# Gated linear attention multiplied by SiLU of a top-2 expert mixture

A Trainium2 kernel in raw Bass, and a series of changes to it. Each change is traced through the code, then its result is given.

Each block is 512 tokens, held as four tiles of 128 partitions, and `phases` runs a software pipeline in which one full trip works on five blocks at once, `at(2)` down to `at(-2)`, over eight steps e. In a trip, `at(2)` is normalised and transposed, `at(1)` is projected and routed, `at(0)` goes through the expert up projections, `at(-1)` through the linear-attention state, and `at(-2)` through the output product and the store. The tensor engine shares one PSUM bank, `misc_ps`, among the transposes, projections, decay sums and output projection, and keeps `state_ps`, four `h_ps` and two `y_ps` banks for the rest. The scalar, vector and gpsimd engines each run their own list of steps, and the sync engine moves data to and from HBM. Order between engines comes only from counted semaphores, whose wait values in the pipeline are mostly computed from the block number.

## The inputs

The reference program's inputs, by name, type and shape:

~~~text
L0_attn_inputs: float32 [32, 256, 128]
L0_attn_Wq: float32 [128, 64]
L0_attn_Wk: float32 [128, 64]
L0_attn_Wg1: float32 [128, 16]
L0_attn_Wg2: float32 [16, 64]
L0_attn_Wv: float32 [128, 128]
L0_attn_Wg: float32 [128, 128]
L0_attn_bg: float32 [128]
L0_attn_Wo: float32 [128, 128]
L0_ffn_router_w: float32 [8, 128]
L0_ffn_w1: float32 [8, 128, 256]
L0_ffn_w2: float32 [8, 256, 128]
~~~

## The kernel

This version passes the check below.

~~~python
from contextlib import ExitStack
import concourse.bass as bass
from concourse import mybir
ALU = mybir.AluOpType
ACT = mybir.ActivationFunctionType
AX_X = mybir.AxisListType.X
F32 = mybir.dt.float32
F16 = mybir.dt.float16
U32 = mybir.dt.uint32
P = 128
TILES = 4
TOK = TILES * P
HEADS, DK, DV = 16, 4, 8
KW = HEADS * DK
SW = HEADS * DK * DV
EXPERTS = 8
FH = 2
GATE_NORM = 16.0
EPS = 1e-5
CQ, CK, CG, CR, CV, CO, CW = 0, 64, 128, 192, 200, 328, 456
def gla_moe_kernel(nc, x, Wq, Wk, Wg1, Wg2, Wv, Wg, bg, Wo, router_w, w1, w2, out):
    blocks = x.shape[0] * x.shape[1] // TOK
    assert blocks % 2 == 0 and blocks >= 8
    xb = x.rearrange("(n s) (c p) d -> n p (s c) d", s=2, p=P)
    ob = out.rearrange("(n s) (c p) d -> n p (s c) d", s=2, p=P)
    with ExitStack() as ctx:
        def sb(name, shape, dt=F32):
            return ctx.enter_context(nc.sbuf_tensor(name, shape, dt))
        def sem(name):
            return ctx.enter_context(nc.semaphore(name))
        def ps(name):
            return ctx.enter_context(nc.psum_tensor(name, [P, 512], F32))
        h_ps = [ps(f"h_ps{i}") for i in range(4)]
        y_ps = [ps(f"y_ps{i}") for i in range(2)]
        state_ps = ps("state_ps")
        misc_ps = ps("misc_ps")
        wall = sb("wall", [P, CW])
        wall_hi, wall_lo = sb("wall_hi", [P, CW], F16), sb("wall_lo", [P, CW], F16)
        w1_raw, w2_raw = sb("w1_raw", [P, EXPERTS, 256]), sb("w2_raw", [P, EXPERTS, FH, P])
        w1_hi, w1_lo = sb("w1_hi", [P, EXPERTS, 256], F16), sb("w1_lo", [P, EXPERTS, 256], F16)
        w2_hi, w2_lo = sb("w2_hi", [P, EXPERTS, FH, P], F16), sb("w2_lo", [P, EXPERTS, FH, P], F16)
        wo = sb("wo", [P, P])
        wg1_in, wg2_in, router_in = sb("wg1_in", [P, 16]), sb("wg2_in", [16, KW]), sb("router_in", [EXPERTS, P])
        wg1_t = sb("wg1_t", [16, P])
        vmean = sb("vmean", [P, HEADS])
        bg_row, ones_row, bias = sb("bg_row", [1, P]), sb("ones_row", [1, P]), sb("bias", [P, P])
        ident, tri, first_half = sb("ident", [P, P]), sb("tri", [P, P]), sb("first_half", [P, P])
        second_half, last_row, decay_sum = sb("second_half", [P, P]), sb("last_row", [P, P]), sb("decay_sum", [P, P])
        expert_no = sb("expert_no", [P, TILES, EXPERTS])
        minus_half = sb("minus_half", [P, TILES * HEADS])
        x_in = [sb(f"x_in{i}", [P, TILES, P]) for i in range(2)]
        x_res = [sb(f"x_res{i}", [P, TILES, P]) for i in range(2)]
        y_out = [sb(f"y_out{i}", [P, TILES, P]) for i in range(2)]
        acc = [sb(f"acc{i}", [P, TILES, P]) for i in range(2)]
        attn = [sb(f"attn{i}", [P, TOK]) for i in range(2)]
        xt_hi = [sb(f"xt_hi{i}", [P, TOK], F16) for i in range(2)]
        xt_lo = [sb(f"xt_lo{i}", [P, TOK], F16) for i in range(2)]
        proj = [sb(f"proj{i}", [P, TILES, CW]) for i in range(2)]
        q_dec, k_dec, carry_dec = sb("q_dec", [P, TILES, KW]), sb("k_dec", [P, TILES, KW]), sb("carry_dec", [P, 2, KW])
        mix = [sb(f"mix{i}", [P, TILES, EXPERTS]) for i in range(2)]
        stats, moments = sb("stats", [P, TILES, 6]), sb("moments", [P, TILES, 2])
        var_eps, rstd = sb("var_eps", [P, TILES]), sb("rstd", [P, TILES])
        xn = sb("xn", [P, TILES, P])
        kg_neg, kg_exp, kg_ln, log_g = (sb(n, [P, TILES, KW]) for n in ("kg_neg", "kg_exp", "kg_ln", "log_g"))
        e_pos, e_neg = sb("e_pos", [P, TILES, KW]), sb("e_neg", [P, TILES, KW])
        top, top_no = sb("top", [P, TILES, 8]), sb("top_no", [P, TILES, 8], U32)
        top_nof, gap, gap_t = sb("top_nof", [P, TILES, 8]), sb("gap", [P, TILES]), sb("gap_t", [P, TILES])
        p1, p2 = sb("p1", [P, TILES]), sb("p2", [P, TILES])
        pick1, pick2 = sb("pick1", [P, TILES, EXPERTS]), sb("pick2", [P, TILES, EXPERTS])
        kv = [sb(f"kv{i}", [P, SW]) for i in range(4)]
        carry = [sb(f"carry{i}", [P, SW]) for i in range(2)]
        qs = [sb(f"qs{i}", [P, SW]) for i in range(2)]
        o, o_sq = sb("o", [P, TILES, P]), sb("o_sq", [P, TILES, P])
        o_var, o_r = sb("o_var", [P, TILES * HEADS]), sb("o_r", [P, TILES * HEADS])
        o_ve, o_ln = sb("o_ve", [P, TILES * HEADS]), sb("o_ln", [P, TILES * HEADS])
        gate_in, gate_t, gate = (sb(n, [P, TILES, P]) for n in ("gate_in", "gate_t", "gate"))
        o_n, go = sb("o_n", [P, TILES, P]), sb("go", [P, TILES, P])
        go_t = sb("go_t", [P, TOK])
        sil_t, fin1, fin2 = (sb(n, [P, TOK]) for n in ("sil_t", "fin1", "fin2"))
        h_act = [[sb(f"h_act{i}{f}", [P, TOK]) for f in range(FH)] for i in range(2)]
        h_hi = [[sb(f"h_hi{i}{f}", [P, TOK], F16) for f in range(FH)] for i in range(4)]
        h_lo = [[sb(f"h_lo{i}{f}", [P, TOK], F16) for f in range(FH)] for i in range(4)]
        w_small, w_moe, consts, ones_made = sem("w_small"), sem("w_moe"), sem("consts"), sem("ones_made")
        wprep, wprep_pe, split_done = sem("wprep"), sem("wprep_pe"), sem("split_done")
        dve_past = sem("dve_past")
        x_loaded = [sem(f"x_loaded{i}") for i in range(2)]
        res_loaded = [sem(f"res_loaded{i}") for i in range(2)]
        stored = [sem(f"stored{i}") for i in range(2)]
        ln_step, rstd_done, xn_done = sem("ln_step"), sem("rstd_done"), sem("xn_done")
        xt_turned, xt_hi_done, xt_lo_done = sem("xt_turned"), sem("xt_hi_done"), sem("xt_lo_done")
        proj_done, proj_copied = sem("proj_done"), sem("proj_copied")
        router_step, gap_done, gap_t_done, mix_done = sem("router_step"), sem("gap_done"), sem("gap_t_done"), sem("mix_done")
        kg_neg_done, kg_exp_done, kg_ln_done, log_g_done = (
            sem("kg_neg_done"), sem("kg_exp_done"), sem("kg_ln_done"), sem("log_g_done"))
        decay_done, e_done, q_done, k_done = sem("decay_done"), sem("e_done"), sem("q_done"), sem("k_done")
        kv_done, state_done, carry_done = sem("kv_done"), sem("state_done"), sem("carry_done")
        qs_done, o_done, o_sq_done, o_var_done, o_ve_done, o_ln_done, o_r_done = (
            sem("qs_done"), sem("o_done"), sem("o_sq_done"), sem("o_var_done"), sem("o_ve_done"), sem("o_ln_done"),
            sem("o_r_done"))
        gate_in_done, gate_t_done, gate_done, o_n_done, go_done = (
            sem("gate_in_done"), sem("gate_t_done"), sem("gate_done"), sem("o_n_done"), sem("go_done"))
        go_turned, go_t_done, wo_done, attn_done = sem("go_turned"), sem("go_t_done"), sem("wo_done"), sem("attn_done")
        up_done, gelu_done = sem("up_done"), sem("gelu_done")
        lo_done = [sem(f"lo_done{f}") for f in range(FH)]
        down_done, added = sem("down_done"), sem("added")
        sil_done, fin1_done, fin2_done, out_done = sem("sil_done"), sem("fin1_done"), sem("fin2_done"), sem("out_done")
        STATE_SLOTS = (0, 2, 4, 5)
        def wait(eng, s, value):
            if not isinstance(value, int) or value > 0:
                eng.wait_ge(s, value)
        def phases(eng, phase):
            def run(pair, k, least, most):
                def at(d):
                    i = k + d
                    return (2 * pair + i, pair + i // 2, i % 2) if least <= d <= most else None
                phase(at)
            run(0, -2, 2, 2)
            run(0, -1, 1, 2)
            run(0, 0, 0, 2)
            run(0, 1, -1, 2)
            run(0, 2, -2, 2)
            with eng.Fori(1, blocks // 2 - 2) as pair:
                run(pair, 1, -2, 2)
                run(pair, 2, -2, 2)
            run(0, blocks - 3, -2, 2)
            run(0, blocks - 2, -2, 1)
            run(0, blocks - 1, -2, 0)
            run(0, blocks, -2, -1)
            run(0, blocks + 1, -2, -2)
        block = ctx.enter_context(nc.Block())
        @block.sync
        def _(sp):
            sp.dma_start(x_in[0][:, :, :], xb[0]).then_inc(x_loaded[0], 16)
            for dst, src in ((wall[:, CQ:CQ + KW], Wq), (wall[:, CK:CK + KW], Wk), (wall[:, CV:CV + P], Wv),
                             (wall[:, CO:CO + P], Wg), (wg1_in[:, :], Wg1), (wg2_in[:, :], Wg2),
                             (router_in[:, :], router_w), (wo[:, :], Wo),
                             (bg_row[:, :], bg.rearrange("(a n) -> a n", a=1))):
                sp.dma_start(dst, src).then_inc(w_small, 16)
            sp.dma_start(w1_raw[:, :, :], w1.rearrange("e d f -> d e f")).then_inc(w_moe, 16)
            sp.dma_start(w2_raw[:, :, :, :], w2.rearrange("e (h p) d -> p e h d", p=P)).then_inc(w_moe, 16)
            def phase(at):
                if at(2) and not (isinstance(at(2)[0], int) and at(2)[0] == 0):
                    n, half, par = at(2)
                    wait(sp, xn_done, n - 1)
                    sp.dma_start(x_in[par][:, :, :], xb[n]).then_inc(x_loaded[par], 16)
                if at(-1):
                    m, mh, mp = at(-1)
                    wait(sp, out_done, m - 1)
                    sp.dma_start(x_res[mp][:, :, :], xb[m]).then_inc(res_loaded[mp], 16)
                if at(-2):
                    b, bh, bp = at(-2)
                    wait(sp, out_done, b + 1)
                    sp.dma_start(ob[b], y_out[bp][:, :, :]).then_inc(stored[bp], 16)
            phases(sp, phase)
            sp.wait_ge(stored[0], 16 * (blocks // 2))
            sp.wait_ge(stored[1], 16 * (blocks // 2))
        @block.gpsimd
        def _(pool):
            pool.memset(ones_row[:, :], 1.0).then_inc(ones_made, 1)
            made = 0
            for m, v in ((ident, 0.0), (tri, 1.0), (first_half, 1.0), (second_half, 1.0), (last_row, 1.0),
                         (carry[0], 0.0), (carry[1], 0.0), (minus_half, -0.5)):
                pool.memset(m[:, :], v).then_inc(consts, 1)
                made += 1
            for e in range(EXPERTS):
                pool.memset(expert_no[:, :, e:e + 1], float(e)).then_inc(consts, 1)
                made += 1
            pool.wait_ge(consts, made)
            for m, op, base, rows, cols, fill in (
                    (ident, ALU.not_equal, 0, 1, -1, 1.0),
                    (tri, ALU.is_ge, 0, -1, 1, 0.0),
                    (first_half, ALU.is_ge, P // 2 - 1, -1, 0, 0.0),
                    (second_half, ALU.is_ge, -(P // 2), 1, 0, 0.0),
                    (last_row, ALU.is_ge, 1 - P, 1, 0, 0.0)):
                pool.affine_select(out=m[:, :], in_=m[:, :], compare_op=op, fill=fill, base=base,
                                   pattern=[[cols, P]], channel_multiplier=rows).then_inc(consts, 1)
            def outer(b, bp, j):
                if j == 0:
                    wait(pool, k_done, b + 1)
                    wait(pool, state_done, 4 * b)
                kk = k_dec[:, j, :].rearrange("p (h k a) -> p h k a", h=HEADS, a=1).broadcast_to([P, HEADS, DK, DV])
                vv = proj[bp][:, j, CV:CV + P].rearrange("p (h a v) -> p h a v", h=HEADS, a=1).broadcast_to([P, HEADS, DK, DV])
                pool.tensor_tensor(kv[j][:, :].rearrange("p (h k v) -> p h k v", h=HEADS, k=DK), kk, vv,
                                   ALU.mult).then_inc(kv_done, 1)
            def low(b, e):
                h = h_act[e % 2][1]
                wait(pool, down_done, 8 * b + e - 3)
                wait(pool, gelu_done, 16 * b + 2 * e + 2)
                pool.tensor_tensor(h_lo[e % 4][1][:, :], h[:, :], h_hi[e % 4][1][:, :],
                                   ALU.subtract).then_inc(lo_done[1], 1)
            def phase(at):
                for e in range(EXPERTS):
                    if at(2) and e == 4:
                        n, half, par = at(2)
                        wait(pool, ln_step, 3 * n + 3)
                        wait(pool, xn_done, n)
                        pool.tensor_tensor(rstd[:, :], var_eps[:, :], minus_half[:, 0:TILES],
                                           ALU.pow).then_inc(rstd_done, 1)
                    if at(0):
                        low(at(0)[0], e)
                    if at(-1) and e < 2:
                        m, mh, mp = at(-1)
                        outer(m, mp, 2 + e)
                    if at(-2) and e == 2:
                        m2, _, bp = at(-2)
                        wait(pool, attn_done, m2 + 1)
                        wait(pool, added, 8 * m2 + 8)
                        wait(pool, fin2_done, m2)
                        pool.tensor_tensor(fin1[:, :], acc[bp][:, :, :].rearrange("p t d -> p (t d)"), attn[bp][:, :],
                                           ALU.mult).then_inc(fin1_done, 1)
                    if at(0) and e == 4:
                        b, bh, bp = at(0)
                        wait(pool, gate_done, b)
                        pool.tensor_tensor(gate_in[:, :, :], proj[bp][:, :, CO:CO + P],
                                           bias[:, :].rearrange("p (a n) -> p a n", a=1).broadcast_to([P, TILES, P]),
                                           ALU.add).then_inc(gate_in_done, 1)
                    if at(0) and e == 6:
                        b, bh, bp = at(0)
                        wait(pool, e_done, 3 * b + 3)
                        wait(pool, qs_done, 4 * b)
                        pool.tensor_tensor(k_dec[:, :, :], proj[bp][:, :, CK:CK + KW], e_neg[:, :, :],
                                           ALU.mult).then_inc(k_done, 1)
                        outer(b, bp, 0)
                        pool.tensor_tensor(q_dec[:, :, :], proj[bp][:, :, CQ:CQ + KW], e_pos[:, :, :],
                                           ALU.mult).then_inc(q_done, 1)
                    if at(0) and e == 7:
                        outer(b, bp, 1)
            phases(pool, phase)
        @block.scalar
        def _(act):
            def gelu(b, e):
                for f in range(FH):
                    wait(act, up_done, 16 * b + 2 * e + f + 1)
                    wait(act, down_done, 8 * b + e - 3)
                    wait(act, lo_done[f], 8 * b + e - 1)
                    act.activation(h_hi[e % 4][f][:, :], h_ps[e % 2 * 2 + f][:, :], ACT.Gelu)
                    act.activation(h_act[e % 2][f][:, :], h_ps[e % 2 * 2 + f][:, :], ACT.Gelu).then_inc(gelu_done, 1)
            def exponentials(m, b, n):
                act.preload_act_table_set("natural_log_exp_and_others")
                if m is not None:
                    wait(act, o_ve_done, m + 1)
                    wait(act, o_r_done, m)
                    act.activation(o_ln[:, :], o_ve[:, :], ACT.Ln).then_inc(o_ln_done, 1)
                if n is not None:
                    wait(act, kg_neg_done, n + 1)
                    wait(act, kg_ln_done, n)
                    act.activation(kg_exp[:, :, :], kg_neg[:, :, :], ACT.Exp).then_inc(kg_exp_done, 1)
                if b is not None:
                    wait(act, decay_done, b + 1)
                    wait(act, q_done, b)
                    wait(act, carry_done, 2 * b)
                    dec = misc_ps[:, 0:TILES * KW].rearrange("p (t k) -> p t k", t=TILES)
                    act.activation(e_neg[:, :, :], dec, ACT.Exp, scale=-1.0 / GATE_NORM).then_inc(e_done, 1)
                    act.activation(e_pos[:, :, :], dec, ACT.Exp, scale=1.0 / GATE_NORM).then_inc(e_done, 1)
                    act.activation(carry_dec[:, :, :],
                                   misc_ps[:, TILES * KW:(TILES + 2) * KW].rearrange("p (s k) -> p s k", s=2),
                                   ACT.Exp, scale=1.0 / GATE_NORM).then_inc(e_done, 1)
                if m is not None:
                    wait(act, o_ln_done, m + 1)
                    wait(act, o_n_done, m)
                    act.activation(o_r[:, :], o_ln[:, :], ACT.Exp, scale=-0.5).then_inc(o_r_done, 1)
                if n is not None:
                    wait(act, kg_exp_done, n + 1)
                    wait(act, log_g_done, n)
                    act.activation(kg_ln[:, :, :], kg_exp[:, :, :], ACT.Ln, bias=1.0).then_inc(kg_ln_done, 1)
            def phase(at):
                for e in range(EXPERTS):
                    if at(-1) and e == 6:
                        m = at(-1)[0]
                        wait(act, o_done, 4 * m + 4)
                        wait(act, o_var_done, m)
                        act.activation(o_sq[:, :, :], o[:, :, :], ACT.Square).then_inc(o_sq_done, 1)
                    if at(0):
                        b = at(0)[0]
                        gelu(b, e)
                        if e == 5:
                            wait(act, gate_in_done, b + 1)
                            wait(act, gate_done, b)
                            act.activation(gate_t[:, :, :], gate_in[:, :, :], ACT.Tanh, scale=0.5).then_inc(gate_t_done, 1)
                    if at(-2):
                        m2, _, bp = at(-2)
                        if e == 0:
                            wait(act, go_turned, m2 + 1)
                            wait(act, wo_done, m2)
                            act.activation(go_t[:, :], misc_ps[:, :], ACT.Copy).then_inc(go_t_done, 1)
                        if e == 1:
                            wait(act, wo_done, m2 + 1)
                            wait(act, fin1_done, m2 - 1)
                            act.activation(attn[bp][:, :], misc_ps[:, :], ACT.Copy).then_inc(attn_done, 1)
                    if at(-1):
                        m, _, mp = at(-1)
                        if e == 3:
                            wait(act, added, 8 * m + 8)
                            wait(act, fin2_done, m)
                            act.activation(sil_t[:, :], acc[mp][:, :, :].rearrange("p t d -> p (t d)"), ACT.Tanh,
                                           scale=0.5).then_inc(sil_done, 1)
                    if at(2):
                        n, half, par = at(2)
                        if e == 7:
                            wait(act, xt_turned, n + 1)
                            wait(act, up_done, 16 * (n - 1))
                            wait(act, proj_done, 4 * (n - 1))
                            act.activation(xt_hi[par][:, :], misc_ps[:, :], ACT.Copy).then_inc(xt_hi_done, 1)
                    if at(1):
                        n, half, par = at(1)
                        if e in (2, 3, 4, 5):
                            for j in (e - 2,):
                                wait(act, proj_done, 4 * n + j + 1)
                                if j == 0:
                                    wait(act, gate_in_done, n - 1)
                                    wait(act, kv_done, 4 * (n - 1))
                                    wait(act, mix_done, n - 1)
                                    wait(act, q_done, n - 1)
                                    wait(act, log_g_done, n - 1)
                                act.activation(proj[par][:, j, :], misc_ps[:, 0:CW], ACT.Copy).then_inc(proj_copied, 1)
                        if e == 7:
                            wait(act, gap_done, n + 1)
                            wait(act, router_step, 5 * n - 1)
                            act.activation(gap_t[:, :], gap[:, :], ACT.Tanh, scale=0.5).then_inc(gap_t_done, 1)
                    if e == 6:
                        exponentials(*(at(d)[0] if at(d) else None for d in (-1, 0, 1)))
            phases(act, phase)
        @block.vector
        def _(dve):
            dve.wait_ge(w_small, 16 * 9)
            dve.tensor_reduce(vmean[:, :], wall[:, CV:CV + P].rearrange("p (h v) -> p h v", v=DV), AX_X,
                              ALU.add).then_inc(wprep, 1)
            dve.tensor_scalar(wall[:, CK:CK + KW], wall[:, CK:CK + KW], DK ** -0.5, None, ALU.mult).then_inc(wprep, 1)
            dve.wait_ge(wprep_pe, 1)
            dve.tensor_copy(wg1_t[:, :], misc_ps[0:16, 0:P]).then_inc(wprep, 1)
            dve.tensor_copy(wall[:, CR:CR + EXPERTS], misc_ps[:, P:P + EXPERTS]).then_inc(wprep, 1)
            dve.tensor_copy(bias[:, :], misc_ps[:, 2 * P:3 * P]).then_inc(wprep, 1)
            dve.wait_ge(wprep, 5)
            vv = wall[:, CV:CV + P].rearrange("p (h v) -> p h v", v=DV)
            dve.scalar_tensor_tensor(out=vv, in0=vmean[:, :].rearrange("p (h a) -> p h a", a=1).broadcast_to([P, HEADS, DV]),
                                     scalar=-1.0 / DV, in1=vv, op0=ALU.mult, op1=ALU.add).then_inc(wprep, 1)
            dve.wait_ge(wprep_pe, 2)
            dve.tensor_copy(wall[:, CG:CG + KW], misc_ps[:, 3 * P:3 * P + KW]).then_inc(wprep, 1)
            dve.wait_ge(consts, 16 + 5)
            dve.tensor_tensor(decay_sum[:, :], tri[:, :], first_half[:, :], ALU.subtract).then_inc(wprep, 1)
            dve.wait_ge(wprep, 8)
            dve.tensor_copy(wall_hi[:, :], wall[:, :]).then_inc(wprep, 1)
            dve.wait_ge(wprep, 9)
            dve.tensor_tensor(wall_lo[:, :], wall[:, :], wall_hi[:, :], ALU.subtract).then_inc(split_done, 1)
            def split_moe():
                dve.wait_ge(w_moe, 32)
                dve.tensor_copy(w1_hi[:, :, :], w1_raw[:, :, :]).then_inc(wprep, 1)
                dve.tensor_copy(w2_hi[:, :, :, :], w2_raw[:, :, :, :]).then_inc(wprep, 1)
                dve.wait_ge(wprep, 11)
                dve.tensor_tensor(w1_lo[:, :, :], w1_raw[:, :, :], w1_hi[:, :, :], ALU.subtract).then_inc(split_done, 1)
                dve.tensor_tensor(w2_lo[:, :, :, :], w2_raw[:, :, :, :], w2_hi[:, :, :, :],
                                  ALU.subtract).then_inc(split_done, 1)
            def layer_norm(n, half, par):
                wait(dve, x_loaded[par], 16 * (half + 1))
                wait(dve, ln_step, 3 * n - 1)
                wait(dve, xn_done, n)
                wait(dve, rstd_done, n)
                for j in range(TILES):
                    i = dve.bn_stats(stats[:, j, :], x_in[par][:, j, :])
                i.then_inc(ln_step, 1)
                wait(dve, ln_step, 3 * n + 1)
                dve.sem_inc(dve_past, 1)
                for j in range(TILES):
                    i = dve.bn_aggr(moments[:, j, :], stats[:, j, :])
                i.then_inc(ln_step, 1)
                wait(dve, ln_step, 3 * n + 2)
                dve.tensor_scalar(var_eps[:, :], moments[:, :, 1], EPS, None, ALU.add).then_inc(ln_step, 1)
            def normalise(n, half, par):
                wait(dve, rstd_done, n + 1)
                wait(dve, xt_turned, n)
                for j in range(TILES):
                    i = dve.tensor_scalar(xn[:, j, :], x_in[par][:, j, :], moments[:, j, 0:1], rstd[:, j:j + 1],
                                          ALU.subtract, ALU.mult)
                i.then_inc(xn_done, 1)
            def x_low(n, par):
                wait(dve, xt_hi_done, n + 1)
                dve.tensor_tensor(xt_lo[par][:, :], misc_ps[:, :], xt_hi[par][:, :], ALU.subtract).then_inc(xt_lo_done, 1)
            def negative_abs(n, par):
                wait(dve, proj_copied, 4 * n + 4)
                wait(dve, kg_exp_done, n)
                kg = proj[par][:, :, CG:CG + KW]
                dve.scalar_tensor_tensor(out=kg_neg[:, :, :], in0=kg, scalar=-1.0, in1=kg, op0=ALU.mult,
                                         op1=ALU.min).then_inc(kg_neg_done, 1)
            def router(n, par):
                wait(dve, mix_done, n)
                wait(dve, gap_t_done, n)
                dve.sem_inc(dve_past, 1)
                for j in range(TILES):
                    i = dve.max(top[:, j, :], proj[par][:, j, CR:CR + EXPERTS])
                i.then_inc(router_step, 1)
                wait(dve, router_step, 5 * n + 1)
                dve.tensor_tensor(gap[:, :], top[:, :, 1], top[:, :, 0], ALU.subtract).then_inc(gap_done, 1)
                for j in range(TILES):
                    i = dve.max_index(top_no[:, j, :], top[:, j, :], proj[par][:, j, CR:CR + EXPERTS])
                i.then_inc(router_step, 1)
                wait(dve, router_step, 5 * n + 2)
                dve.tensor_copy(top_nof[:, :, :], top_no[:, :, :]).then_inc(router_step, 1)
                wait(dve, router_step, 5 * n + 3)
                for k, pick in enumerate((pick1, pick2)):
                    i = dve.tensor_tensor(pick[:, :, :], expert_no[:, :, :],
                                          top_nof[:, :, k:k + 1].broadcast_to([P, TILES, EXPERTS]), ALU.is_equal)
            def mix_weights(n, par):
                wait(dve, gap_t_done, n + 1)
                dve.tensor_scalar(p1[:, :], gap_t[:, :], -0.5, 0.5, ALU.mult, ALU.add)
                dve.tensor_scalar(p2[:, :], gap_t[:, :], 0.5, 0.5, ALU.mult, ALU.add).then_inc(router_step, 1)
                wait(dve, router_step, 5 * n + 4)
                for pick, pk in ((pick1, p1), (pick2, p2)):
                    i = dve.tensor_tensor(pick[:, :, :], pick[:, :, :],
                                          pk[:, :].rearrange("p (t a) -> p t a", a=1).broadcast_to([P, TILES, EXPERTS]), ALU.mult)
                i.then_inc(router_step, 1)
                wait(dve, router_step, 5 * n + 5)
                wait(dve, added, 8 * (n - 1))
                dve.tensor_tensor(mix[par][:, :, :], pick1[:, :, :], pick2[:, :, :], ALU.add).then_inc(mix_done, 1)
            def log_gate(n, par):
                wait(dve, kg_ln_done, n + 1)
                wait(dve, decay_done, n)
                dve.scalar_tensor_tensor(out=log_g[:, :, :], in0=proj[par][:, :, CG:CG + KW], scalar=0.0,
                                         in1=kg_ln[:, :, :], op0=ALU.min, op1=ALU.subtract).then_inc(log_g_done, 1)
            def carry_on(b, bp, s):
                wait(dve, state_done, 4 * b + 2 * s + 1)
                wait(dve, state_done, 4 * (b - 1) + 2 * s + 2)
                dd = carry_dec[96:P, s, :].rearrange("p (h k a) -> p h k a", h=HEADS, a=1).broadcast_to([P - 96, HEADS, DK, DV])
                dve.tensor_tensor(carry[s][96:P, :].rearrange("p (h k v) -> p h k v", h=HEADS, k=DK),
                                  state_ps[96:P, :].rearrange("p (h k v) -> p h k v", h=HEADS, k=DK), dd,
                                  ALU.mult).then_inc(carry_done, 1)
            def read_state(b, bp, j):
                wait(dve, o_done, 4 * b + j - 1)
                wait(dve, state_done, 4 * b + j + 1)
                wait(dve, q_done, b + 1)
                qq = q_dec[:, j, :].rearrange("p (h k a) -> p h k a", h=HEADS, a=1).broadcast_to([P, HEADS, DK, DV])
                dve.tensor_tensor(qs[j % 2][:, :].rearrange("p (h k v) -> p h k v", h=HEADS, k=DK),
                                  state_ps[:, :].rearrange("p (h k v) -> p h k v", h=HEADS, k=DK), qq,
                                  ALU.mult).then_inc(qs_done, 1)
            def sum_keys(b, bp, j):
                wait(dve, qs_done, 4 * b + j + 1)
                if j == 0:
                    wait(dve, o_n_done, b)
                dve.tensor_reduce(o[:, j, :].rearrange("p (h v) -> p h v", h=HEADS),
                                  qs[j % 2][:, :].rearrange("p (h k v) -> p h v k", h=HEADS, k=DK), AX_X,
                                  ALU.add).then_inc(o_done, 1)
            def head_var(b):
                wait(dve, o_sq_done, b + 1)
                wait(dve, o_ln_done, b)
                dve.tensor_reduce(o_var[:, :], o_sq[:, :, :].rearrange("p t (h v) -> p (t h) v", v=DV), AX_X,
                                  ALU.add).then_inc(o_var_done, 1)
                wait(dve, o_var_done, b + 1)
                dve.tensor_scalar(o_ve[:, :], o_var[:, :], 4.0 / DV, 4.0 * EPS, ALU.mult,
                                  ALU.add).then_inc(o_ve_done, 1)
            def gate_silu(b):
                wait(dve, gate_t_done, b + 1)
                wait(dve, go_done, b)
                dve.scalar_tensor_tensor(out=gate[:, :, :], in0=gate_t[:, :, :], scalar=1.0, in1=gate_in[:, :, :],
                                         op0=ALU.add, op1=ALU.mult).then_inc(gate_done, 1)
            def gated(b):
                wait(dve, o_r_done, b + 1)
                wait(dve, go_done, b)
                dve.tensor_tensor(o_n[:, :, :].rearrange("p t (h v) -> p (t h) v", v=DV),
                                  o[:, :, :].rearrange("p t (h v) -> p (t h) v", v=DV),
                                  o_r[:, :].rearrange("p (h a) -> p h a", a=1).broadcast_to([P, TILES * HEADS, DV]),
                                  ALU.mult).then_inc(o_n_done, 1)
                wait(dve, o_n_done, b + 1)
                wait(dve, gate_done, b + 1)
                wait(dve, go_turned, b)
                dve.tensor_tensor(go[:, :, :], o_n[:, :, :], gate[:, :, :], ALU.mult).then_inc(go_done, 1)
            def low(b, e):
                wait(dve, down_done, 8 * b + e - 3)
                wait(dve, gelu_done, 16 * b + 2 * e + 1)
                dve.tensor_tensor(h_lo[e % 4][0][:, :], h_act[e % 2][0][:, :], h_hi[e % 4][0][:, :],
                                  ALU.subtract).then_inc(lo_done[0], 1)
            def add_expert(b, bp, e):
                wait(dve, down_done, 8 * b + e + 1)
                if e == 0:
                    wait(dve, mix_done, b + 1)
                    wait(dve, fin1_done, b - 1)
                else:
                    wait(dve, added, 8 * b + e)
                for j in range(TILES):
                    y, w = y_ps[e % 2][:, j * P:(j + 1) * P], mix[bp][:, j, e:e + 1]
                    if e == 0:
                        i = dve.tensor_scalar(acc[bp][:, j, :], y, w, None, ALU.mult)
                    else:
                        i = dve.scalar_tensor_tensor(out=acc[bp][:, j, :], in0=y, scalar=w, in1=acc[bp][:, j, :],
                                                     op0=ALU.mult, op1=ALU.add)
                i.then_inc(added, 1)
            def finish(b, bh, bp):
                wait(dve, fin1_done, b + 1)
                wait(dve, sil_done, b + 1)
                wait(dve, out_done, b)
                dve.scalar_tensor_tensor(out=fin2[:, :], in0=sil_t[:, :], scalar=1.0, in1=fin1[:, :], op0=ALU.add,
                                         op1=ALU.mult).then_inc(fin2_done, 1)
                wait(dve, fin2_done, b + 1)
                wait(dve, res_loaded[bp], 16 * (bh + 1))
                wait(dve, stored[bp], 16 * bh)
                dve.scalar_tensor_tensor(out=y_out[bp][:, :, :].rearrange("p t d -> p (t d)"), in0=fin2[:, :],
                                         scalar=0.5, in1=x_res[bp][:, :, :].rearrange("p t d -> p (t d)"),
                                         op0=ALU.mult, op1=ALU.add).then_inc(out_done, 1)
            def phase(at):
                for e in range(EXPERTS):
                    if at(1) and e == 6:
                        negative_abs(at(1)[0], at(1)[2])
                    if at(-1) and e == 6:
                        head_var(at(-1)[0])
                    if at(0):
                        low(at(0)[0], e)
                    if at(1) and e == 0:
                        x_low(at(1)[0], at(1)[2])
                    if at(0) and e >= 4:
                        add_expert(at(0)[0], at(0)[2], e - 4)
                    if at(-1) and e < 4:
                        add_expert(at(-1)[0], at(-1)[2], EXPERTS - 4 + e)
                    if at(2) and e == 3:
                        layer_norm(*at(2))
                    if at(2) and e == 5:
                        normalise(*at(2))
                    if at(-2) and e == 2:
                        finish(*at(-2))
                    if at(-1):
                        m, mh, mp = at(-1)
                        for j, slot in enumerate(STATE_SLOTS):
                            if e == slot:
                                if j % 2 == 0:
                                    carry_on(m, mp, j // 2)
                                read_state(m, mp, j)
                                sum_keys(m, mp, j)
                        if e == 1:
                            gate_silu(m)
                        if e == 7:
                            gated(m)
                    if at(1):
                        n, half, par = at(1)
                        if e == 6:
                            router(n, par)
                        if e == 7:
                            log_gate(n, par)
                            mix_weights(n, par)
                        if e == 4 and not at(0):
                            split_moe()
            phases(dve, phase)
        @block.tensor
        def _(pe):
            pe.wait_ge(consts, 16 + 5)
            pe.wait_ge(ones_made, 1)
            pe.wait_ge(w_small, 16 * 9)
            pe.transpose(misc_ps[0:16, 0:P], wg1_in[:, :], ident[:, :])
            pe.transpose(misc_ps[:, P:P + EXPERTS], router_in[:, :], ident[0:EXPERTS, 0:EXPERTS])
            pe.matmul(misc_ps[:, 2 * P:3 * P], ones_row[:, :], bg_row[:, :], start=True, stop=True).then_inc(wprep_pe, 1)
            pe.wait_ge(wprep, 5)
            pe.matmul(misc_ps[:, 3 * P:3 * P + KW], wg1_t[:, :], wg2_in[:, :], start=True, stop=True).then_inc(wprep_pe, 1)
            pe.wait_ge(split_done, 1)
            def three(dst, a_hi, a_lo, b_hi, b_lo, start=True, stop=True):
                pe.matmul(dst, a_hi, b_hi, start=start, stop=False)
                pe.matmul(dst, a_hi, b_lo, start=False, stop=False)
                return pe.matmul(dst, a_lo, b_hi, start=False, stop=stop)
            def up(b, bp, e):
                if e == 0:
                    wait(pe, xt_lo_done, b + 1)
                    if isinstance(b, int) and b == 0:
                        pe.wait_ge(split_done, 3)
                for f in range(FH):
                    wait(pe, gelu_done, 16 * b + 2 * e + f - 3)
                    c = slice(f * P, (f + 1) * P)
                    three(h_ps[e % 2 * 2 + f][:, :], w1_hi[:, e, c], w1_lo[:, e, c], xt_hi[bp][:, :],
                          xt_lo[bp][:, :]).then_inc(up_done, 1)
            def down(b, e):
                wait(pe, lo_done[0], 8 * b + e + 1)
                wait(pe, lo_done[1], 8 * b + e + 1)
                wait(pe, added, 8 * b + e - 1)
                for j in range(TILES):
                    c = slice(j * P, (j + 1) * P)
                    for f in range(FH):
                        i = three(y_ps[e % 2][:, c], h_hi[e % 4][f][:, c], h_lo[e % 4][f][:, c], w2_hi[:, e, f, :],
                                  w2_lo[:, e, f, :], start=(f == 0), stop=(f == FH - 1))
                i.then_inc(down_done, 1)
            def project(n, par, j):
                if j == 0:
                    wait(pe, xt_lo_done, n + 1)
                    wait(pe, attn_done, n - 2)
                else:
                    wait(pe, proj_copied, 4 * n + j)
                c = slice(j * P, (j + 1) * P)
                three(misc_ps[:, 0:CW], xt_hi[par][:, c], xt_lo[par][:, c], wall_hi[:, :],
                      wall_lo[:, :]).then_inc(proj_done, 1)
            def states(b, j):
                wait(pe, kv_done, 4 * b + j + 1)
                wait(pe, qs_done, 4 * b + j)
                if j % 2 == 0:
                    pe.matmul(state_ps[:, :], tri[:, :], kv[j][:, :], start=True, stop=True).then_inc(state_done, 1)
                else:
                    wait(pe, carry_done, 2 * b + j // 2 + 1)
                    pe.matmul(state_ps[:, :], tri[:, :], kv[j][:, :], start=True, stop=False)
                    pe.matmul(state_ps[:, :], last_row[:, :], carry[j // 2][:, :], start=False,
                              stop=True).then_inc(state_done, 1)
            def decay(b, last):
                wait(pe, log_g_done, b + 1)
                if last:
                    wait(pe, attn_done, b - 1)
                else:
                    wait(pe, proj_copied, 4 * b + 8)
                pe.matmul(misc_ps[:, 0:TILES * KW], decay_sum[:, :],
                          log_g[:, :, :].rearrange("p t k -> p (t k)"), start=True, stop=True)
                dst = misc_ps[:, TILES * KW:(TILES + 2) * KW].rearrange("p (s k) -> p s k", s=2)
                pe.matmul(dst, second_half[:, :], log_g[:, 0:TILES:2, :], start=True, stop=False)
                pe.matmul(dst, first_half[:, :], log_g[:, 1:TILES:2, :], start=False,
                          stop=True).then_inc(decay_done, 1)
            def phase(at):
                for e in range(EXPERTS):
                    if at(0):
                        b = at(0)[0]
                        up(b, at(0)[2], e)
                    if at(0) and e >= 3:
                        down(b, e - 3)
                    if at(-1) and e < 3:
                        down(at(-1)[0], EXPERTS - 3 + e)
                    if at(0) and e == 6:
                        decay(b, not at(1))
                    if at(2) and e == 7:
                        n, half, par = at(2)
                        wait(pe, xn_done, n + 1)
                        wait(pe, e_done, 3 * (n - 1))
                        if isinstance(n, int) and n == 1:
                            wait(pe, proj_copied, 4)
                        for j in range(TILES):
                            i = pe.transpose(misc_ps[:, j * P:(j + 1) * P], xn[:, j, :], ident[:, :])
                        i.then_inc(xt_turned, 1)
                    if at(-2):
                        m2 = at(-2)[0]
                        if e == 0:
                            wait(pe, go_done, m2 + 1)
                            if at(1):
                                wait(pe, xt_lo_done, m2 + 4)
                            elif at(-1):
                                wait(pe, e_done, 3 * (m2 + 2))
                            else:
                                wait(pe, attn_done, m2)
                            for j in range(TILES):
                                i = pe.transpose(misc_ps[:, j * P:(j + 1) * P], go[:, j, :], ident[:, :])
                            i.then_inc(go_turned, 1)
                        if e == 1:
                            wait(pe, go_t_done, m2 + 1)
                            for j in range(TILES):
                                c = slice(j * P, (j + 1) * P)
                                i = pe.matmul(misc_ps[:, c], go_t[:, c], wo[:, :], start=True, stop=True)
                            i.then_inc(wo_done, 1)
                    if at(1) and e in (2, 3, 4, 5):
                        project(at(1)[0], at(1)[2], e - 2)
                    if at(-1) and e in STATE_SLOTS:
                        states(at(-1)[0], STATE_SLOTS.index(e))
            phases(pe, phase)
_INS = ['L0_attn_inputs', 'L0_attn_Wq', 'L0_attn_Wk', 'L0_attn_Wg1', 'L0_attn_Wg2', 'L0_attn_Wv', 'L0_attn_Wg',
        'L0_attn_bg', 'L0_attn_Wo', 'L0_ffn_router_w', 'L0_ffn_w1', 'L0_ffn_w2']
_OUTS = [((32, 256, 128), 'float32')]
def kernel(**inputs):
    import numpy as _np
    import concourse.bacc as _bacc
    from concourse import mybir as _mybir
    from concourse.bass_utils import run_bass_kernel_spmd as _run
    nc = _bacc.Bacc("TRN2", target_bir_lowering=False, num_devices=1)
    arrays, args = {}, []
    for name in _INS:
        a = _np.ascontiguousarray(inputs[name])
        arrays[f"in_{name}_dram"] = a
        args.append(nc.dram_tensor(f"in_{name}_dram", a.shape, _mybir.dt.from_np(a.dtype), kind="ExternalInput").ap())
    for i, (shape, dtype) in enumerate(_OUTS):
        dt = _mybir.dt.from_np(_np.dtype(dtype))
        args.append(nc.dram_tensor(f"out_{i}_dram", shape, dt, kind="ExternalOutput").ap())
    gla_moe_kernel(nc, *args)
    r = _run(nc, [arrays], core_ids=[0])
    got = tuple(r.results[0][f"out_{i}_dram"] for i in range(len(_OUTS)))
    return got[0]
~~~

## The check

Each version is built for the chip and then run in the instruction-level simulator with its race detector on. The run must end, and the outputs must be finite and agree with the reference within bounds. A version can fail by a data race (a PSUM bank conflict among them), a semaphore race, a deadlock, NaN or inf, wrong values, a read of memory that it has not written, or a refusal by the build. The simulator fills memory that was never written with NaN and refuses most reads of bytes that still belong to an earlier tile.

## Change 1, to the kernel above

~~~diff
--- before.py
+++ after.py
@@ -498,12 +498,8 @@
                 for e in range(EXPERTS):
                     if at(1) and e == 6:
                         negative_abs(at(1)[0], at(1)[2])
-                    if at(-1) and e == 6:
-                        head_var(at(-1)[0])
                     if at(0):
                         low(at(0)[0], e)
-                    if at(1) and e == 0:
-                        x_low(at(1)[0], at(1)[2])
                     if at(0) and e >= 4:
                         add_expert(at(0)[0], at(0)[2], e - 4)
                     if at(-1) and e < 4:
@@ -514,6 +510,17 @@
                         normalise(*at(2))
                     if at(-2) and e == 2:
                         finish(*at(-2))
+                    if at(1):
+                        n, half, par = at(1)
+                        if e == 0:
+                            x_low(n, par)
+                        if e == 6:
+                            router(n, par)
+                        if e == 7:
+                            log_gate(n, par)
+                            mix_weights(n, par)
+                        if e == 4 and not at(0):
+                            split_moe()
                     if at(-1):
                         m, mh, mp = at(-1)
                         for j, slot in enumerate(STATE_SLOTS):
~~~

The change puts an at(1) branch with x_low, router, log_gate, mix_weights and split_moe ahead of the at(-1) state work in the Vector phase and takes out the earlier head_var and x_low calls. Two things are to be checked: whether o_ve_done still reaches the m + 1 that exponentials waits for, and whether router_step advances by exactly five per block.

`head_var` raises `o_ve_done`, and the diff takes out its one call, `head_var(at(-1)[0])`. The count stays 0, while `exponentials` asks for m + 1 = 1 in `run(0, 1, -1, 2)`, the first trip with an `at(-1)` block. `router` adds three to `router_step` and `mix_weights` two. The old `at(1)` branch at the end of `phase` is untouched, so both now run twice and the count rises by ten per block.

Both faults lie further on than a third. In `run(0, -1, 1, 2)`, step 4, `at(1)` is block 0 and `at(0)` is None, so `split_moe()` runs twice, before `router` at step 6. The first call waits for `wprep` 11, which covers work up to the copy into `w2_hi`, then issues the subtraction that reads `w1_hi` and raises `split_done`.

The second call waits only for `w_moe` 32, already met, before its copy overwrites `w1_hi`. That wait does not cover the subtraction's read, so the write races with it. The values are the same, so a chip's bytes would survive this one.

Verdict: it fails with a data race.

Result: the version failed with a data race.

~~~text
RaceCondition: Single-core race (core 0)
WRITE(w1_hi) without proper synchronization with prior op READ(w1_hi) which is DVE instruction #36, but this WRITE is only synchronized with DVE instructions through #35.
Prior Instruction I-1903 : DVE TensorTensor wait:S[wprep]>=11 out=[dt.float16@w1_lo_set:[[2048, 128], [1, 2048]]] in=[dt.float32@w1_raw_set:[[2048, 128], [1, 2048]], dt.float16@w1_hi_set:[[2048, 128], [1, 2048]]] op=AluOpType.subtract  update:S[split_done]++1
Current Instruction I-1906 : DVE TensorCopy wait:S[w_moe]>=32 out=[dt.float16@w1_hi_set:[[2048, 128], [1, 2048]]] in=[dt.float32@w1_raw_set:[[2048, 128], [1, 2048]]]  update:S[wprep]++1
~~~

## Change 2, to the kernel above

~~~diff
--- before.py
+++ after.py
@@ -265,11 +265,6 @@
                     act.activation(kg_ln[:, :, :], kg_exp[:, :, :], ACT.Ln, bias=1.0).then_inc(kg_ln_done, 1)
             def phase(at):
                 for e in range(EXPERTS):
-                    if at(-1) and e == 6:
-                        m = at(-1)[0]
-                        wait(act, o_done, 4 * m + 4)
-                        wait(act, o_var_done, m)
-                        act.activation(o_sq[:, :, :], o[:, :, :], ACT.Square).then_inc(o_sq_done, 1)
                     if at(0):
                         b = at(0)[0]
                         gelu(b, e)
@@ -294,6 +289,10 @@
                             wait(act, fin2_done, m)
                             act.activation(sil_t[:, :], acc[mp][:, :, :].rearrange("p t d -> p (t d)"), ACT.Tanh,
                                            scale=0.5).then_inc(sil_done, 1)
+                        if e == 5:
+                            wait(act, o_done, 4 * m + 4)
+                            wait(act, o_var_done, m)
+                            act.activation(o_sq[:, :, :], o[:, :, :], ACT.Square).then_inc(o_sq_done, 1)
                     if at(2):
                         n, half, par = at(2)
                         if e == 7:
@@ -384,7 +383,6 @@
             def router(n, par):
                 wait(dve, mix_done, n)
                 wait(dve, gap_t_done, n)
-                dve.sem_inc(dve_past, 1)
                 for j in range(TILES):
                     i = dve.max(top[:, j, :], proj[par][:, j, CR:CR + EXPERTS])
                 i.then_inc(router_step, 1)
@@ -498,22 +496,29 @@
                 for e in range(EXPERTS):
                     if at(1) and e == 6:
                         negative_abs(at(1)[0], at(1)[2])
-                    if at(-1) and e == 6:
-                        head_var(at(-1)[0])
                     if at(0):
                         low(at(0)[0], e)
-                    if at(1) and e == 0:
-                        x_low(at(1)[0], at(1)[2])
                     if at(0) and e >= 4:
                         add_expert(at(0)[0], at(0)[2], e - 4)
                     if at(-1) and e < 4:
                         add_expert(at(-1)[0], at(-1)[2], EXPERTS - 4 + e)
                     if at(2) and e == 3:
                         layer_norm(*at(2))
-                    if at(2) and e == 5:
+                    if at(2) and e == 6:
                         normalise(*at(2))
                     if at(-2) and e == 2:
                         finish(*at(-2))
+                    if at(1):
+                        n, half, par = at(1)
+                        if e == 0:
+                            x_low(n, par)
+                        if e == 6:
+                            router(n, par)
+                        if e == 7:
+                            log_gate(n, par)
+                            mix_weights(n, par)
+                        if e == 4 and not at(0):
+                            split_moe()
                     if at(-1):
                         m, mh, mp = at(-1)
                         for j, slot in enumerate(STATE_SLOTS):
@@ -524,17 +529,10 @@
                                 sum_keys(m, mp, j)
                         if e == 1:
                             gate_silu(m)
+                        if e == 6:
+                            head_var(m)
                         if e == 7:
                             gated(m)
-                    if at(1):
-                        n, half, par = at(1)
-                        if e == 6:
-                            router(n, par)
-                        if e == 7:
-                            log_gate(n, par)
-                            mix_weights(n, par)
-                        if e == 4 and not at(0):
-                            split_moe()
             phases(dve, phase)
         @block.tensor
         def _(pe):
@@ -607,12 +605,8 @@
                     if at(0):
                         b = at(0)[0]
                         up(b, at(0)[2], e)
-                    if at(0) and e >= 3:
-                        down(b, e - 3)
-                    if at(-1) and e < 3:
-                        down(at(-1)[0], EXPERTS - 3 + e)
-                    if at(0) and e == 6:
-                        decay(b, not at(1))
+                        if e == 6:
+                            decay(b, not at(1))
                     if at(2) and e == 7:
                         n, half, par = at(2)
                         wait(pe, xn_done, n + 1)
@@ -643,6 +637,10 @@
                             i.then_inc(wo_done, 1)
                     if at(1) and e in (2, 3, 4, 5):
                         project(at(1)[0], at(1)[2], e - 2)
+                    if at(0) and e >= 3:
+                        down(b, e - 3)
+                    if at(-1) and e < 3:
+                        down(at(-1)[0], EXPERTS - 3 + e)
                     if at(-1) and e in STATE_SLOTS:
                         states(at(-1)[0], STATE_SLOTS.index(e))
             phases(pe, phase)
~~~

The change issues o_sq, x_low, head_var, normalise and the tensor engine's down calls later or earlier in their phases, and drops router's increment of dve_past. Two things are to be checked: whether router's writes to top stay ordered after their earlier readers without that increment, and whether the new orders of down, project, x_low and o_sq leave no circular wait between engines.

The four `dve.max` calls write `top`; in block n - 1 it was read by the subtraction into `gap` and by `dve.max_index`. `wait(dve, mix_done, n)` needs the mix add of block n - 1, which waited for `router_step` 5(n - 1) + 5, and `max_index` made the second of those five. `wait(dve, gap_t_done, n)` needs the Tanh that waited for `gap_done` n, the subtraction's increment. Neither chain contains `dve_past`.

With `at(0)` = b, let n = b + 1 and m = b - 1. `down` at step e needs `lo_done` from three steps back and `added` from step e - 1; `add_expert` needs the `down` of step e - 1. `project` with j > 0 needs the copy one step back. `x_low` needs `xt_hi_done` from the previous step 7 and precedes `read_state`, so the `go` transposes get `xt_lo_done` n + 1 and `states` follows.

`o_sq` at step 5 needs `o_done` 4m + 4, hence `states(m, 3)` behind `project(n, 3)`. That asks `proj_copied` for 4n + 3, made at step 4, not for the copy queued behind `o_sq`. At step 6 `decay` needs `proj_copied` 4n + 4 and `head_var` needs `o_sq_done` m + 1, both from scalar step 5, and `normalise` needs `rstd_done` from gpsimd step 4. No circle closes.

Verdict: it passes the check.

Result: the version passed the check.

## Change 3, on top of change 2

~~~diff
--- before.py
+++ after.py
@@ -266,12 +266,7 @@
             def phase(at):
                 for e in range(EXPERTS):
                     if at(0):
-                        b = at(0)[0]
-                        gelu(b, e)
-                        if e == 5:
-                            wait(act, gate_in_done, b + 1)
-                            wait(act, gate_done, b)
-                            act.activation(gate_t[:, :, :], gate_in[:, :, :], ACT.Tanh, scale=0.5).then_inc(gate_t_done, 1)
+                        gelu(at(0)[0], e)
                     if at(-2):
                         m2, _, bp = at(-2)
                         if e == 0:
@@ -293,6 +288,10 @@
                             wait(act, o_done, 4 * m + 4)
                             wait(act, o_var_done, m)
                             act.activation(o_sq[:, :, :], o[:, :, :], ACT.Square).then_inc(o_sq_done, 1)
+                        if e == 4:
+                            wait(act, gate_in_done, m + 1)
+                            wait(act, gate_done, m)
+                            act.activation(gate_t[:, :, :], gate_in[:, :, :], ACT.Tanh, scale=0.5).then_inc(gate_t_done, 1)
                     if at(2):
                         n, half, par = at(2)
                         if e == 7:
@@ -383,6 +382,7 @@
             def router(n, par):
                 wait(dve, mix_done, n)
                 wait(dve, gap_t_done, n)
+                dve.sem_inc(dve_past, 1)
                 for j in range(TILES):
                     i = dve.max(top[:, j, :], proj[par][:, j, CR:CR + EXPERTS])
                 i.then_inc(router_step, 1)
@@ -527,10 +527,9 @@
                                     carry_on(m, mp, j // 2)
                                 read_state(m, mp, j)
                                 sum_keys(m, mp, j)
-                        if e == 1:
-                            gate_silu(m)
                         if e == 6:
                             head_var(m)
+                            gate_silu(m)
                         if e == 7:
                             gated(m)
             phases(dve, phase)
~~~

The change moves the Tanh into gate_t to step 4 of the at(-1) work and gate_silu to step 6, and restores router's dve_past increment. Two things are to be checked: whether gate_in and gate_t stay intact until gate_silu has read them, and whether gpsimd's step 4 wait on gate_done can be met without needing lo_done[1] increments queued behind it.

For block b, gpsimd rewrites `gate_in` at step 4 behind `wait(pool, gate_done, b)`. The old contents belong to m = b - 1, and `gate_done` reaches m + 1 = b when `gate_silu(m)` has read `gate_in` and `gate_t`. That call waited for `gate_t_done` m + 1, so the Tanh has read `gate_in` too. The Tanh for block b comes one trip later and waits for `gate_done` b before it rewrites `gate_t`. Both tiles stay intact until read.

`gate_silu(m)` stands at Vector step 6. Ahead of its step 4 wait, gpsimd has issued the `rstd` power and `low(b, 4)`, so `rstd_done` can reach b + 3 and `lo_done[1]` 8b + 5. Through step 6, `normalise` asks for exactly b + 3, `gelu(b, 6)` asks `lo_done[1]` for 8b + 6 - 1 = 8b + 5, and `down(b, 3)` asks for 8b + 4.

The Tanh at scalar step 4 needs `gate_in_done` m + 1, counted in the trip before. The increment queued behind gpsimd's wait, 8b + 6 from `low(b, 5)`, is first asked for by `gelu(b, 7)` at step 7. The wait is therefore met.

Verdict: it passes the check.

Result: the version passed the check.

## Change 4, to the kernel above

~~~diff
--- before.py
+++ after.py
@@ -502,8 +502,6 @@
                         head_var(at(-1)[0])
                     if at(0):
                         low(at(0)[0], e)
-                    if at(1) and e == 0:
-                        x_low(at(1)[0], at(1)[2])
                     if at(0) and e >= 4:
                         add_expert(at(0)[0], at(0)[2], e - 4)
                     if at(-1) and e < 4:
@@ -528,6 +526,8 @@
                             gated(m)
                     if at(1):
                         n, half, par = at(1)
+                        if e == 0:
+                            x_low(n, par)
                         if e == 6:
                             router(n, par)
                         if e == 7:
~~~

The change moves the x_low call at step 0 of the Vector phase from before add_expert to the at(1) branch after the at(-1) state work. Two things are to be checked: whether misc_ps still holds the transposed x when x_low reads it, and whether read_state's state_done wait can be met while the go transposes wait for xt_lo_done.

The transposes of x for block n fill `misc_ps` at step 7 of the trip before. The next writers are the `go` transposes, which wait for `xt_lo_done` m2 + 4 = n + 1, or, in trips without `at(-2)`, `project` with j = 0, which waits for the same n + 1. `x_low(n)` makes that count after its read, so the data is intact however late it runs.

The first trip with an `at(-2)` block is `run(0, 2, -2, 2)`: m2 = 0, m = 1, n = 3. On entry `state_done` is 4, from block 0, and `xt_lo_done` is 3, from blocks 0, 1 and 2.

At Vector step 0 the state work now precedes `x_low(3, par)`. `carry_on` comes first and waits for `state_done` 4·1 + 0 + 1 = 5, the count `read_state` also asks for. The fifth increment belongs to `states(1, 0)`, last in the tensor engine's step 0, behind the `go` transposes. Those stop at `wait(pe, xt_lo_done, m2 + 4)`, asking for 4. The fourth increment is `x_low(3, par)`, queued behind `carry_on`. Each engine waits for the other, and neither moves.

Verdict: it deadlocks.

Result: the version deadlocked.

~~~text
DeadlockException: Deadlock detected!
simulate(): machine quiescent with 16 timeline(s) still parked — deadlock:
  Core 0: DVE waits for PE, PE waits for DVE.
  The program has branches, so an instruction said to be still to come may never run.
  Core 0: DVE is stuck at I-2215 (EventSemaphore, just before kernel.py:423): state_done (Sem135) is 4 and must be >= 5. PE I-4146 (Matmult, kernel.py:587) would add 1, but comes 5 instructions after I-4140, where PE is stuck; 27 more instructions would add to it.
  Core 0: PE is stuck at I-4140 (Matmult, kernel.py:636): xt_lo_done (Sem119) is 3 and must be >= 4. DVE I-2225 (TensorTensor, kernel.py:377) would add 1, but comes 6 instructions after I-2215, where DVE is stuck; 4 more instru
~~~

## Change 5, on top of change 2

~~~diff
--- before.py
+++ after.py
@@ -383,6 +383,7 @@
             def router(n, par):
                 wait(dve, mix_done, n)
                 wait(dve, gap_t_done, n)
+                dve.sem_inc(dve_past, 1)
                 for j in range(TILES):
                     i = dve.max(top[:, j, :], proj[par][:, j, CR:CR + EXPERTS])
                 i.then_inc(router_step, 1)
@@ -504,7 +505,7 @@
                         add_expert(at(-1)[0], at(-1)[2], EXPERTS - 4 + e)
                     if at(2) and e == 3:
                         layer_norm(*at(2))
-                    if at(2) and e == 6:
+                    if at(2) and e == 5:
                         normalise(*at(2))
                     if at(-2) and e == 2:
                         finish(*at(-2))
~~~

The change restores the dve_past increment in router and moves the normalise call from step 6 back to step 5 of the Vector phase. Two things are to be checked: whether rstd_done can reach n + 1 at step 5 without depending on Vector work queued behind normalise, and whether router's mix_done and gap_t_done waits still cover its writes to top and gap with the increment between.

For the `at(2)` block n, gpsimd writes `rstd` first thing at step 4, after `ln_step` 3n + 3 and `xn_done` n. `layer_norm` makes the third `ln_step` increment at Vector step 3, and `xn_done` n comes from the previous trip's `normalise`. With `at(0)` = b and m = b - 1, gpsimd's earlier `low` calls ask for at most `down_done` 8b, made by `down(m, 7)` at tensor step 2. That needs `added` 8m + 6, from Vector step 1. Those `low` calls also ask for at most `gelu_done` 16b + 8, from scalar step 3, and the product into `fin1` asks for `attn_done` from scalar step 1 and for counts made in the trip before. `normalise` also waits for `xt_turned` n, raised at step 7 of the trip before. Behind it in step 5 stand `read_state` and `sum_keys` with j = 3, which none of these need.

In `router`, n is the `at(1)` block. `mix_done` n follows `router_step` 5(n - 1) + 5, past the previous `max_index` reads of `top`. `gap_t_done` n follows the Tanh's read of `gap`, and that Tanh waited for the subtraction that read `top`. `dve.sem_inc(dve_past, 1)` names no tile and follows both waits. The four `dve.max` calls come after it in a queue that the Trainium skill's PSUM page calls strict FIFO, so both waits still cover them.

Verdict: it passes the check.

Result: the version passed the check.
